# Two cross-attention layers with a routed-expert block and a block-quantised feed-forward

A Trainium2 kernel in raw Bass, and a series of changes to it. Each change is traced through the code, then its result is given.

The kernel keeps the residual stream of 16 batches of 112 tokens in `X` and runs two attention layers, an expert block after the first and a block-quantised feed-forward after the second. In each layer a first loop projects keys and queries into fp16 high and low parts and stores them to `kscr` and `qscr`; a second loop reloads them with `load_kq` into two alternating buffer sets and overlaps the row maxima of batch `g + 1` with the exponentials and value sums of batch `g`. The sync queue issues the DMAs, PE does the matmuls and transposes, ACT the exponentials and copies, and DVE the maxima, norms, routing and quantisation. Counting semaphores order the engines, several of them given a head start by `pe.sem_inc`. Most dependent DVE operations go through `Chain.link`, which increments `s_dch` and at once waits for the exact count.

## The inputs

The reference program's inputs, by name, type and shape:

~~~text
x: float32 [16, 112, 256]
ctx_1024: float32 [16, 375, 256]
L0_xattn_Wq: float32 [256, 256]
L0_xattn_bq: float32 [256]
L0_xattn_Wk: float32 [256, 256]
L0_xattn_bk: float32 [256]
L0_xattn_Wv: float32 [256, 256]
L0_xattn_bv: float32 [256]
L0_xattn_Wo: float32 [256, 256]
L0_xattn_bo: float32 [256]
L0_ffn_classifier_weight: float32 [40, 256]
L0_ffn_e_score_correction_bias: float32 [40]
L0_ffn_gate_up_proj: float32 [40, 256, 256]
L0_ffn_down_proj: float32 [32, 256, 128]
L1_xattn_Wq: float32 [256, 256]
L1_xattn_bq: float32 [256]
L1_xattn_Wk: float32 [256, 256]
L1_xattn_bk: float32 [256]
L1_xattn_Wv: float32 [256, 256]
L1_xattn_bv: float32 [256]
L1_xattn_Wp: float32 [256, 256]
L1_xattn_bp: float32 [256]
L1_ffn_w_gate: float32 [704, 256]
L1_ffn_w_up: float32 [704, 256]
L1_ffn_w_down: float32 [256, 704]
~~~

## The kernel

This version passes the check below.

~~~python
import numpy as np
import concourse.bass as bass
from concourse import mybir
from contextlib import ExitStack
F32 = mybir.dt.float32
F16 = mybir.dt.float16
U32 = mybir.dt.uint32
ALU = mybir.AluOpType
ACT = mybir.ActivationFunctionType
AX_X = mybir.AxisListType.X
B, S, D = 16, 112, 256
M = 375
KC = 125
NJ = M // KC
H, HD = 16, 16
C2 = D // 128
PAIRS = H // 2
GT, GI = 4, 4
ER, EZ, TOPK, EI = 32, 8, 6, 128
ET = ER + EZ
ESCALE = 2.5
CH = 4
CB = B // CH
CT = CB * S
FI = 704
FCH = [128] * 5 + [64]
EPS = 1e-5
PRED = 1.0 - 2.0 ** -22
MAGIC = 1.5 * 2.0 ** 22
class Chain:
    def __init__(self, eng, sem):
        self.eng, self.sem, self.base, self.i, self.per, self.k = eng, sem, 0, None, 0, 0
    def enter(self, i, per):
        self.i, self.per, self.k = i, per, 0
    def leave(self, trips):
        assert self.k == self.per, f"{self.k} links in a pass, not {self.per}"
        self.base += trips * self.per
        self.i, self.k = None, 0
    def link(self, ins):
        ins.then_inc(self.sem, 1)
        self.k += 1
        if self.i is None:
            self.base += 1
            self.k = 0
            self.eng.wait_ge(self.sem, self.base)
        else:
            self.eng.wait_ge(self.sem, self.i * self.per + (self.base + self.k))
def build(nc, x, ctxT, attn, wc, ebias, wgu, wdn, fg, fu, fd, out):
    ctx = ExitStack()
    with ctx:
        def sb(name, shape, dt=F32):
            return ctx.enter_context(nc.sbuf_tensor(name, shape, dt))
        def sem(name):
            return ctx.enter_context(nc.semaphore(name))
        kscr = nc.dram_tensor("kscr", (B, 2, D, M), F16, kind="Internal").ap()
        qscr = nc.dram_tensor("qscr", (B, 2, D, S), F16, kind="Internal").ap()
        X = sb("X", [S, B * D])
        ident = sb("ident", [128, 128])
        ident16 = sb("ident16", [128, 128], F16)
        wq = [sb(f"wq{l}", [128, C2, D]) for l in (0, 1)]
        wk = [sb(f"wk{l}", [128, C2, D]) for l in (0, 1)]
        wv = [sb(f"wv{l}", [128, C2, D]) for l in (0, 1)]
        wo = [sb(f"wo{l}", [128, GT, D]) for l in (0, 1)]
        bqk = [sb(f"bqk{l}", [128, 2 * C2]) for l in (0, 1)]
        bvb = [sb(f"bvb{l}", [128, D]) for l in (0, 1)]
        ctx_sb = [sb(f"ctx{p}", [128, C2, M]) for p in (0, 1)]
        stats = sb("stats", [128, 6])
        mv2 = sb("mv2", [128, 2])
        junk = sb("junk", [128, 1])
        mv = sb("mv", [128, 2 * B])
        var, nt, rstd = (sb(n, [128, B]) for n in ("var", "nt", "rstd"))
        xn = [sb(f"xn{p}", [128, D]) for p in (0, 1)]
        xT = [sb(f"xT{p}", [128, C2, S]) for p in (0, 1)]
        ksp = [sb(f"ksp{p}", [128, 2, C2, M], F16) for p in (0, 1)]
        qsp = [sb(f"qsp{p}", [128, 2, C2, S], F16) for p in (0, 1)]
        Kp = [sb(f"Kp{p}", [128, PAIRS, M], F16) for p in (0, 1)]
        Qz = [sb(f"Qz{p}", [128, PAIRS, 2, S], F16) for p in (0, 1)]
        Vx = [sb(f"Vx{p}", [128, NJ, H, 32]) for p in (0, 1)]
        Pr = [sb(f"Pr{p}", [128, NJ, H, S]) for p in (0, 1)]
        ext = sb("ext", [128, H])
        mm16 = sb("mm16", [128, 2 * H], F16)
        mT = sb("mT", [128, S], F16)
        den = sb("den", [128, GT, S])
        On = sb("On", [128, GT, S])
        xT2 = sb("xT2", [128, C2, B * S])
        wc_sb = sb("wc_sb", [128, C2, ET])
        eb_sb = sb("eb_sb", [128, ET])
        W = sb("W", [128, B * ET])
        rt = sb("rt", [128, 8, ET])
        r8 = sb("r8", [128, 8])
        rs = sb("rs", [128, 4])
        wgu_sb = [sb(f"wgu{p}", [128, C2, 2 * EI]) for p in (0, 1)]
        wdn_sb = [sb(f"wdn{p}", [128, D]) for p in (0, 1)]
        gs = [sb(f"gs{p}", [128, CT]) for p in (0, 1)]
        hE = [sb(f"hE{p}", [128, CT]) for p in (0, 1)]
        wraw = sb("wraw", [128, 6 * D])
        fgT = sb("fgT", [128, C2, FI])
        fuT = sb("fuT", [128, C2, FI])
        fdT = sb("fdT", [128, 6, D])
        sg = sb("sg", [128, FI])
        hf = sb("hf", [128, FI])
        qh = sb("qh", [128, FI])
        xq = sb("xq", [128, D])
        xqT = sb("xqT", [128, C2, S])
        hT = sb("hT", [128, 6, S])
        rc6 = sb("rc6", [128, 96])
        amax = sb("amax", [128, 96])
        sc6 = sb("sc6", [128, 96])
        spare = Pr[0][:, :, :, :].rearrange("r j h q -> r (j h q)")
        qr, qc, wqu = (spare[:, 6 * D * n:6 * D * (n + 1)] for n in range(3))
        ps = ctx.enter_context(nc.psum_tensor("ps", [128, 8, 512], F32))
        s_w = sem("s_w")
        s_id = sem("s_id")
        s_ms = sem("s_ms")
        s_wo = sem("s_wo")
        s_dch = sem("s_dch")
        s_mv = sem("s_mv")
        s_moe = sem("s_moe")
        s_ctx = [sem(f"s_ctx{p}") for p in (0, 1)]
        s_xn, s_tx, s_xT = sem("s_xn"), sem("s_tx"), sem("s_xT")
        s_km, s_qm = sem("s_km"), sem("s_qm")
        s_kh, s_kl, s_qh, s_ql = sem("s_kh"), sem("s_kl"), sem("s_qh"), sem("s_ql")
        s_kst = [sem(f"s_kst{p}") for p in (0, 1)]
        s_kq = [sem(f"s_kq{p}") for p in (0, 1)]
        s_vc = [sem(f"s_vc{p}") for p in (0, 1)]
        s_sq, s_mx, s_mm, s_mt, s_mT = sem("s_sq"), sem("s_mx"), sem("s_mm"), sem("s_mt"), sem("s_mT")
        s_fl = sem("s_fl")
        s_vm, s_ve = sem("s_vm"), sem("s_ve")
        s_st, s_ex = sem("s_st"), sem("s_ex")
        s_av, s_on, s_ym, s_y = sem("s_av"), sem("s_on"), sem("s_ym"), sem("s_y")
        s_rxn, s_rt, s_rxT, s_lg, s_lx, s_re = (sem(n) for n in ("s_rxn", "s_rt", "s_rxT", "s_lg", "s_lx", "s_re"))
        s_rT2, s_xe = sem("s_rT2"), sem("s_xe")
        s_ew = [sem(f"s_ew{p}") for p in (0, 1)]
        s_gu, s_si, s_he, s_yd, s_ya = (sem(n) for n in ("s_gu", "s_si", "s_he", "s_yd", "s_ya"))
        s_fw = sem("s_fw")
        s_fq, s_ft, s_fe = sem("s_fq"), sem("s_ft"), sem("s_fe")
        s_zm = sem("s_zm")
        s_zx, s_zt, s_zT = sem("s_zx"), sem("s_zt"), sem("s_zT")
        s_zg, s_zs, s_zh, s_zht, s_zhT, s_zd, s_zy = (sem(n) for n in (
            "s_zg", "s_zs", "s_zh", "s_zht", "s_zhT", "s_zd", "s_zy"))
        s_out = sem("s_out")
        block = ctx.enter_context(nc.Block())
        NW = 2 * 5 + 2 * 0 + 1 + 2
        def kslot(s):
            return (0, 0, 1)[s]
        def qslot(s):
            return (0, 1, 0)[s]
        @block.sync
        def _(sp):
            sp.dma_start(X[:, :].rearrange("q (b d) -> q b d", b=B), x.rearrange("b q d -> q b d")).then_inc(s_w, 16)
            for l in (0, 1):
                a = attn[l]
                for dst, src in ((wq[l], a["wq"]), (wk[l], a["wk"]), (wv[l], a["wv"])):
                    sp.dma_start(dst[:, :, :], src.rearrange("(c p) o -> p c o", p=128)).then_inc(s_w, 16)
                sp.dma_start(bqk[l][:, :], a["bqk"]).then_inc(s_w, 16)
                sp.dma_start(bvb[l][:, :], a["bv"].partition_broadcast(128)).then_inc(s_w, 16)
            sp.dma_start(wc_sb[:, :, :], wc.rearrange("(c p) o -> p c o", p=128)).then_inc(s_w, 16)
            sp.dma_start(eb_sb[:, :], ebias.partition_broadcast(128)).then_inc(s_w, 16)
            sp.wait_ge(s_ms, 2)
            for l in (0, 1):
                for i in range(GI):
                    sp.dma_start(wo[l][32 * i:32 * i + HD, :, :],
                                 attn[l]["wo"].rearrange("(t i d) o -> i d t o", t=GT, i=GI)[i]).then_inc(s_wo, 16)
                sp.dma_start(wo[l][HD:HD + 1, 0, :], attn[l]["bo"]).then_inc(s_wo, 16)
            for l in (0, 1):
                def load_ctx(b, par, sems, free, val):
                    sp.wait_ge(free, val)
                    sp.dma_start(ctx_sb[par][:, :, :],
                                 ctxT[bass.ds(b, 1)].rearrange("b (c p) m -> p (b c) m", p=128)).then_inc(sems[par], 16)
                if l == 1:
                    sp.wait_ge(s_moe, 1)
                with sp.Fori(0, B // 2) as i:
                    for par in (0, 1):
                        load_ctx(i * 2 + par, par, s_ctx, s_km, i * 2 + (B * l + par + 1))
                    for par in (0, 1):
                        n = i * 2 + (B * l + par + 1)
                        for s_part in (s_kh, s_kl, s_qh, s_ql):
                            sp.wait_ge(s_part, n)
                        sp.dma_start(kscr[bass.ds(i * 2 + par, 1)].rearrange("b s (c p) m -> p (b s c) m", p=128),
                                     ksp[par][:, :, :, :].rearrange("p s c m -> p (s c) m")).then_inc(s_kst[par], 16)
                        sp.dma_start(qscr[bass.ds(i * 2 + par, 1)].rearrange("b s (c p) m -> p (b s c) m", p=128),
                                     qsp[par][:, :, :, :].rearrange("p s c m -> p (s c) m")).then_inc(s_kst[par], 16)
                for par in (0, 1):
                    sp.wait_ge(s_kst[par], 32 * (B // 2) * (l + 1))
                def load_kq(b, par):
                    sp.dma_start(ctx_sb[par][:, :, :],
                                 ctxT[bass.ds(b, 1)].rearrange("b (c p) m -> p (b c) m", p=128)).then_inc(s_vc[par], 16)
                    for s in range(3):
                        kd = kscr[bass.ds(b, 1), kslot(s)].rearrange("b (p r) m -> r (b p) m", r=32)
                        sp.dma_start(Kp[par][32 * s:32 * s + 32, :, :], kd).then_inc(s_kq[par], 16)
                        for a in (0, 1):
                            qd = qscr[bass.ds(b, 1), qslot(s)].rearrange("b (p a r) m -> a r (b p) m", a=2, r=HD)[a]
                            r0 = 32 * s + HD * a
                            sp.dma_start(Qz[par][r0:r0 + HD, :, a, :], qd).then_inc(s_kq[par], 16)
                sp.wait_ge(s_mv, 7)
                def flatten(g, par):
                    sp.wait_ge(s_mT, g + 1)
                    for part in (0, 1):
                        sp.dma_start(Qz[par][96 + part:97 + part, :, :, :].rearrange("o p a q -> o (p a) q"),
                                     mT[H * part:H * part + H, :]).then_inc(s_fl, 16)
                load_kq(0, 0)
                load_kq(1, 1)
                flatten(B * l, 0)
                with sp.Fori(0, B // 2 - 1) as i:
                    for par in (0, 1):
                        flatten(i * 2 + (B * l + par + 1), 1 - par)
                        sp.wait_ge(s_av, i * 2 + (B * l + par + 2))
                        load_kq(i * 2 + (par + 2), par)
                flatten(B * l + B - 1, 1)
                if l == 0:
                    with sp.Fori(0, ER // 2) as i:
                        for par in (0, 1):
                            sp.wait_ge(s_yd, i * (2 * CH) + (CH * (par + 1)))
                            e = i * 2 + par
                            sp.dma_start(wgu_sb[par][:, :, :], wgu[bass.ds(e, 1)].rearrange(
                                "e (c p) o -> p (e c) o", p=128)).then_inc(s_ew[par], 16)
                            sp.dma_start(wdn_sb[par][:, :], wdn[bass.ds(e, 1)].rearrange(
                                "e p o -> p (e o)")).then_inc(s_ew[par], 16)
            for n, w in enumerate((fg, fu)):
                if n >= 1:
                    sp.wait_ge(s_fq, n)
                sp.dma_start(wraw[:, 0:5 * D].rearrange("p (t d) -> p t d", d=D),
                             w[0:640, :].rearrange("(t p) d -> p t d", p=128)).then_inc(s_fw, 16)
                sp.dma_start(wraw[0:64, 5 * D:6 * D], w[640:704, :]).then_inc(s_fw, 16)
            sp.wait_ge(s_fq, 2)
            sp.dma_start(wraw[:, 0:2 * FI].rearrange("p (t d) -> p t d", d=FI),
                         fd.rearrange("(t p) d -> p t d", p=128)).then_inc(s_fw, 16)
            with sp.Fori(0, B) as i:
                sp.wait_ge(s_zy, i + 1)
                sp.dma_start(out[bass.ds(i, 1)].rearrange("b q d -> q (b d)"), X[:, bass.ds(i * D, D)]).then_inc(s_out, 16)
            sp.wait_ge(s_out, 16 * B)
        @block.gpsimd
        def _(pool):
            nc.gpsimd.memset(wo[0][:, :, :], 0.0).then_inc(s_ms, 1)
            nc.gpsimd.memset(wo[1][:, :, :], 0.0).then_inc(s_ms, 1)
            nc.gpsimd.memset(ident[:, :], 0.0).then_inc(s_id, 1)
            nc.gpsimd.memset(ident16[:, :], 0.0).then_inc(s_id, 1)
            pool.wait_ge(s_id, 2)
            for m in (ident, ident16):
                nc.gpsimd.affine_select(out=m[:, :], in_=m[:, :], compare_op=ALU.not_equal, fill=1.0, base=0,
                                        pattern=[[-1, 128]], channel_multiplier=1).then_inc(s_id, 1)
        @block.tensor
        def _(pe):
            mm = nc.tensor.matmul
            pe.wait_ge(s_w, 16 * 13)
            pe.wait_ge(s_id, 4)
            pe.wait_ge(s_wo, 16 * 10)
            pe.wait_ge(s_ms, 2)
            pe.wait_ge(s_mv, 7)
            pe.sem_inc(s_km, 2)
            pe.sem_inc(s_av, 1)
            pe.sem_inc(s_mx, 2)
            pe.sem_inc(s_ex, 2)
            for l in (0, 1):
                g0 = B * l
                if l == 1:
                    pe.wait_ge(s_moe, 1)
                with pe.Fori(0, B // 2) as i:
                    for par in (0, 1):
                        n = i * 2 + (g0 + par + 1)
                        pe.wait_ge(s_ctx[par], i * 16 + 16 * (B // 2 * l + 1))
                        pe.wait_ge(s_kl, i * 2 + (g0 + par))
                        for m in range(C2):
                            for c in range(C2):
                                last = mm(ps[:, 2 * par + m, 0:M], wk[l][:, c, 128 * m:128 * m + 128],
                                          ctx_sb[par][:, c, :], start=(c == 0), stop=(c == C2 - 1))
                        last.then_inc(s_km, 1)
                        pe.wait_ge(s_xn, n)
                        for c in range(C2):
                            last = nc.tensor.transpose(ps[:, 6 + par, c * S:(c + 1) * S],
                                                       xn[par][0:S, 128 * c:128 * c + 128], ident[0:S, 0:S])
                        last.then_inc(s_tx, 1)
                        pe.wait_ge(s_xT, n)
                        for m in range(C2):
                            for c in range(C2):
                                last = mm(ps[:, 4 + par, m * S:(m + 1) * S], wq[l][:, c, 128 * m:128 * m + 128],
                                          xT[par][:, c, :], start=(c == 0), stop=(c == C2 - 1))
                        last.then_inc(s_qm, 1)
                pe.wait_ge(s_ql, g0 + B)
                pe.wait_ge(s_kl, g0 + B)
                pe.wait_ge(s_kh, g0 + B)
                pe.wait_ge(s_qh, g0 + B)
                def score_rows(g, par, h):
                    pe.wait_ge(s_mx, g * H + (h + 1))
                    last = mm(ps[0:S, h % 2, 0:M], Qz[par][0:96, h // 2, h % 2, :], Kp[par][0:96, h // 2, :],
                              start=True, stop=True)
                    last.then_inc(s_sq, 1)
                def score_cols(g, par, t, j):
                    k = NJ * t + j
                    pe.wait_ge(s_ex, g * (NJ * GT) + (k + 1))
                    for u in (0, 1):
                        p = 2 * t + u
                        last = mm(ps[0:KC, 2 + k % 2, u * 2 * S:(u + 1) * 2 * S], Kp[par][0:98, p, j * KC:(j + 1) * KC],
                                  Qz[par][0:98, p, :, :].rearrange("r a q -> r (a q)"), start=True, stop=True)
                    last.then_inc(s_st, 1)
                def sum_values(g, par, t):
                    pe.wait_ge(s_ex, g * (NJ * GT) + (NJ * (t + 1) + 2))
                    if t == 0:
                        pe.wait_ge(s_ve, g + 1)
                        pe.wait_ge(s_on, g)
                    for j in range(NJ):
                        for q in range(GI):
                            h = GI * t + q
                            last = mm(ps[32 * q:32 * q + 32, 4, t * S:(t + 1) * S], Vx[par][0:KC, j, h, :],
                                      Pr[par][0:KC, j, h, :], start=(j == 0), stop=(j == NJ - 1))
                    if t == GT - 1:
                        last.then_inc(s_av, 1)
                def turn_maxima(g):
                    pe.wait_ge(s_mm, g + 1)
                    nc.tensor.transpose(ps[0:2 * H, 6, 256:256 + S // 2].bitcast(F16), mm16[0:S, :],
                                        ident16[0:S, 0:S]).then_inc(s_mt, 1)
                def project_values(g, par, n2):
                    pe.wait_ge(s_vc[par], n2)
                    pe.wait_ge(s_mT, g + 1)
                    for j in range(NJ):
                        for c in range(C2):
                            last = mm(ps[0:KC, 5 + j // 2, (j % 2) * D:(j % 2 + 1) * D],
                                      ctx_sb[par][:, c, j * KC:(j + 1) * KC], wv[l][:, c, :],
                                      start=(c == 0), stop=(c == C2 - 1))
                    last.then_inc(s_vm, 1)
                def project_out(g):
                    pe.wait_ge(s_on, g + 1)
                    if not (isinstance(g, int) and g == 0):
                        pe.wait_ge(s_y, g)
                    for t in range(GT):
                        last = mm(ps[0:S, 7, 0:D], On[:, t, :], wo[l][:, t, :], start=(t == 0), stop=(t == GT - 1))
                    last.then_inc(s_ym, 1)
                def batch(g, par, n2, more, n2next):
                    pe.wait_ge(s_fl, g * 32 + 32)
                    for t in range(GT):
                        for j in range(NJ + 1):
                            if j == 0 and t == 0 and more:
                                pe.wait_ge(s_kq[1 - par], n2next * 9)
                            if more:
                                score_rows(g + 1, 1 - par, GT * t + j)
                            if j < NJ:
                                score_cols(g, par, t, j)
                        if t >= 1:
                            sum_values(g, par, t - 1)
                    sum_values(g, par, GT - 1)
                    if more:
                        turn_maxima(g + 1)
                        project_values(g + 1, 1 - par, n2next)
                    project_out(g)
                half = B // 2 * l
                pe.wait_ge(s_kq[0], 16 * 9 * (half + 1))
                for h in range(H):
                    score_rows(g0, 0, h)
                turn_maxima(g0)
                project_values(g0, 0, 16 * (half + 1))
                with pe.Fori(0, B // 2 - 1) as i:
                    batch(i * 2 + g0, 0, None, True, i * 16 + 16 * (half + 1))
                    batch(i * 2 + (g0 + 1), 1, None, True, i * 16 + 16 * (half + 2))
                batch(g0 + B - 2, 0, None, True, 16 * (half + B // 2))
                batch(g0 + B - 1, 1, None, False, None)
                if l == 0:
                    with pe.Fori(0, B // 2) as i:
                        for par in (0, 1):
                            n = i * 2 + (par + 1)
                            pe.wait_ge(s_rxn, n)
                            pe.wait_ge(s_rT2, n - 1)
                            for c in range(C2):
                                last = nc.tensor.transpose(ps[:, par, c * S:(c + 1) * S],
                                                           xn[par][0:S, 128 * c:128 * c + 128], ident[0:S, 0:S])
                            last.then_inc(s_rt, 1)
                            pe.wait_ge(s_rxT, n)
                            for c in range(C2):
                                last = mm(ps[0:S, 2 + par, 0:ET], xT[par][:, c, :], wc_sb[:, c, :],
                                          start=(c == 0), stop=(c == C2 - 1))
                            last.then_inc(s_lg, 1)
                    pe.wait_ge(s_re, B)
                    pe.wait_ge(s_rT2, B)
                    pe.sem_inc(s_yd, 2 * CH)
                    pe.sem_inc(s_he, 1)
                    def up(n, par, c):
                        k = c % 2
                        for half_, bank in ((0, 0), (1, 2)):
                            for q in range(C2):
                                last = mm(ps[:, bank + k, 0:CT], wgu_sb[par][:, q, EI * half_:EI * half_ + EI],
                                          xT2[:, q, c * CT:(c + 1) * CT], start=(q == 0), stop=(q == C2 - 1))
                        last.then_inc(s_gu, 1)
                    def down(n, par, c):
                        k = c % 2
                        pe.wait_ge(s_he, n + 2)
                        pe.wait_ge(s_ya, n)
                        for v in range(CB):
                            last = mm(ps[0:S, 4 + 2 * k + v // 2, (v % 2) * D:(v % 2 + 1) * D],
                                      hE[k][:, v * S:(v + 1) * S], wdn_sb[par][:, :], start=True, stop=True)
                        last.then_inc(s_yd, 1)
                    with pe.Fori(0, ER // 2) as i:
                        for par in (0, 1):
                            pe.wait_ge(s_ew[par], i * 32 + 32)
                            for c in range(CH):
                                n = i * (2 * CH) + (par * CH + c)
                                pe.wait_ge(s_he, n)
                                up(n, par, c)
                                if c >= 1:
                                    down(i * (2 * CH) + (par * CH + c - 1), par, c - 1)
                            down(i * (2 * CH) + (par * CH + CH - 1), par, CH - 1)
            k = 0
            for w, dst in ((0, fgT), (1, fuT), (2, fdT)):
                pe.wait_ge(s_fq, w + 1)
                for a in range(6 if w < 2 else 2):
                    for c in range(C2 if w < 2 else 6):
                        if k >= 2:
                            pe.wait_ge(s_fe, k - 1)
                        if w < 2:
                            src, r, n = wqu[0:FCH[a], a * D + 128 * c:a * D + 128 * c + 128], 128, FCH[a]
                        else:
                            src, r, n = wqu[:, a * FI + 128 * c:a * FI + 128 * c + FCH[c]], FCH[c], 128
                        nc.tensor.transpose(ps[0:r, k % 2, 0:n], src, ident[0:n, 0:n]).then_inc(s_ft, 1)
                        k += 1
            pe.wait_ge(s_fe, k)
            def gate_up(i):
                pe.wait_ge(s_zx, i + 1)
                for c in range(C2):
                    last = nc.tensor.transpose(ps[:, 4, c * S:(c + 1) * S], xq[0:S, 128 * c:128 * c + 128], ident[0:S, 0:S])
                last.then_inc(s_zt, 1)
                pe.wait_ge(s_zT, i + 1)
                pe.wait_ge(s_zm, i)
                for w, bank in ((fgT, 0), (fuT, 2)):
                    for half_ in (0, 1):
                        for c in range(C2):
                            last = mm(ps[0:S, bank + half_, 0:FI // 2], xqT[:, c, :],
                                      w[:, c, half_ * (FI // 2):(half_ + 1) * (FI // 2)],
                                      start=(c == 0), stop=(c == C2 - 1))
                last.then_inc(s_zg, 1)
            def ffn_down(i):
                pe.wait_ge(s_zh, i + 1)
                for c in range(6):
                    last = nc.tensor.transpose(ps[0:FCH[c], 5 + c // 3, (c % 3) * S:(c % 3 + 1) * S],
                                               qh[0:S, 128 * c:128 * c + FCH[c]], ident[0:S, 0:S])
                last.then_inc(s_zht, 1)
                pe.wait_ge(s_zhT, i * 3 + 3)
                for c in range(6):
                    last = mm(ps[0:S, 7, 0:D], hT[0:FCH[c], c, :], fdT[0:FCH[c], c, :], start=(c == 0), stop=(c == 5))
                last.then_inc(s_zd, 1)
            gate_up(0)
            with pe.Fori(0, B - 1) as i:
                gate_up(i + 1)
                ffn_down(i)
            ffn_down(B - 1)
        @block.scalar
        def _(act):
            A = nc.scalar.activation
            for l in (0, 1):
                g0 = B * l
                if l == 0:
                    act.wait_ge(s_w, 16 * 13)
                else:
                    act.wait_ge(s_moe, 1)
                with act.Fori(0, B // 2) as i:
                    for par in (0, 1):
                        n = i * 2 + (g0 + par + 1)
                        act.wait_ge(s_km, n + 2)
                        act.wait_ge(s_kst[par], i * 32 + 32 * (B // 2 * l))
                        for m in range(C2):
                            last = A(ksp[par][:, 0, m, :], ps[:, 2 * par + m, 0:M], ACT.Identity, bias=bqk[l][:, 2 + m:3 + m])
                        last.then_inc(s_kh, 1)
                        act.wait_ge(s_tx, n)
                        A(xT[par][:, :, :].rearrange("p c q -> p (c q)"), ps[:, 6 + par, 0:C2 * S], ACT.Copy).then_inc(s_xT, 1)
                        act.wait_ge(s_qm, n)
                        for m in range(C2):
                            last = A(qsp[par][:, 0, m, :], ps[:, 4 + par, m * S:(m + 1) * S], ACT.Identity,
                                     bias=bqk[l][:, m:m + 1])
                        last.then_inc(s_qh, 1)
                scale = 0.25 if l == 0 else -0.25
                def exps(g, par):
                    for t in range(GT):
                        for j in range(NJ):
                            k = NJ * t + j
                            act.wait_ge(s_st, g * (NJ * GT) + (k + 1))
                            A(Pr[par][0:KC, j, GI * t:GI * t + GI, :].rearrange("r h q -> r (h q)"),
                              ps[0:KC, 2 + k % 2, 0:GI * S], ACT.Exp, scale=scale).then_inc(s_ex, 1)
                with act.Fori(0, B // 2) as i:
                    for par in (0, 1):
                        g = i * 2 + (g0 + par)
                        act.wait_ge(s_av, g)
                        exps(g, par)
                if l == 0:
                    with act.Fori(0, B // 2) as i:
                        for par in (0, 1):
                            n = i * 2 + (par + 1)
                            act.wait_ge(s_rt, n)
                            A(xT[par][:, :, :].rearrange("p c q -> p (c q)"), ps[:, par, 0:C2 * S], ACT.Copy).then_inc(s_rxT, 1)
                            for c in range(C2):
                                last = A(xT2[:, c, bass.ds((i * 2 + par) * S, S)], ps[:, par, c * S:(c + 1) * S], ACT.Copy)
                            last.then_inc(s_rT2, 1)
                            act.wait_ge(s_lx, n)
                            A(rt[0:S, 1, :], rt[0:S, 0, :], ACT.Exp).then_inc(s_xe, 1)
                    with act.Fori(0, ER // 2) as i:
                        for c2 in range(2 * CH):
                            n = i * (2 * CH) + c2
                            k = c2 % 2
                            act.wait_ge(s_gu, n + 1)
                            act.wait_ge(s_he, n)
                            A(gs[k][:, :], ps[:, k, 0:CT], ACT.Silu).then_inc(s_si, 1)
            k = 0
            for w, dst in ((0, fgT), (1, fuT), (2, fdT)):
                for a in range(6 if w < 2 else 2):
                    for c in range(C2 if w < 2 else 6):
                        act.wait_ge(s_ft, k + 1)
                        if w < 2:
                            o, r, n = dst[:, c, 128 * a:128 * a + FCH[a]], 128, FCH[a]
                        else:
                            o, r, n = dst[0:FCH[c], c, 128 * a:128 * a + 128], FCH[c], 128
                        A(o, ps[0:r, k % 2, 0:n], ACT.Copy).then_inc(s_fe, 1)
                        k += 1
            def gate(i):
                act.wait_ge(s_zt, i + 1)
                A(xqT[:, :, :].rearrange("p c q -> p (c q)"), ps[:, 4, 0:C2 * S], ACT.Copy).then_inc(s_zT, 1)
                act.wait_ge(s_zg, i + 1)
                A(sg[0:S, :].rearrange("p (a b) -> p a b", a=2), ps[0:S, 0:2, 0:FI // 2], ACT.Silu).then_inc(s_zs, 1)
            def turned(i):
                act.wait_ge(s_zht, i + 1)
                A(hT[:, 0:3, :].rearrange("p c q -> p (c q)"), ps[:, 5, 0:3 * S], ACT.Copy).then_inc(s_zhT, 1)
                A(hT[:, 3:5, :].rearrange("p c q -> p (c q)"), ps[:, 6, 0:2 * S], ACT.Copy).then_inc(s_zhT, 1)
                A(hT[0:64, 5, :], ps[0:64, 6, 2 * S:3 * S], ACT.Copy).then_inc(s_zhT, 1)
            gate(0)
            with act.Fori(0, B - 1) as i:
                gate(i + 1)
                turned(i)
            turned(B - 1)
        @block.vector
        def _(dve):
            V = nc.vector
            ch = Chain(dve, s_dch)
            def hold():
                V.memset(junk[:, :], 0.0)
            def norms():
                with dve.Fori(0, B) as i:
                    ch.enter(i, 3)
                    ch.link(V.bn_stats(stats[0:S, :], X[:, bass.ds(i * D, D)]))
                    hold()
                    ch.link(V.bn_aggr(mv2[0:S, :], stats[0:S, :]))
                    ch.link(V.tensor_copy(mv[0:S, bass.ds(i * 2, 2)], mv2[0:S, :]))
                ch.leave(B)
                mva = mv[0:S, :].rearrange("p (b e) -> p b e", e=2)
                ch.link(V.tensor_scalar(var[0:S, :], mva[:, :, 1], EPS, None, ALU.add))
                ch.link(V.tensor_scalar(nt[0:S, :].bitcast(U32), var[0:S, :].bitcast(U32), 1, None, ALU.logical_shift_right))
                ch.link(V.tensor_scalar(rstd[0:S, :].bitcast(U32), nt[0:S, :].bitcast(U32), -1.0, float(0x5F3759DF),
                                        ALU.mult, ALU.add))
                for _ in range(4):
                    ch.link(V.tensor_tensor(nt[0:S, :], rstd[0:S, :], rstd[0:S, :], ALU.mult))
                    ch.link(V.tensor_tensor(nt[0:S, :], nt[0:S, :], var[0:S, :], ALU.mult))
                    ch.link(V.tensor_scalar(nt[0:S, :], nt[0:S, :], -0.5, 1.5, ALU.mult, ALU.add))
                    ch.link(V.tensor_tensor(rstd[0:S, :], rstd[0:S, :], nt[0:S, :], ALU.mult))
            def layer_norm(b, dst):
                return V.tensor_scalar(dst[0:S, :], X[:, bass.ds(b * D, D)], mv[0:S, bass.ds(b * 2, 1)],
                                       rstd[0:S, bass.ds(b, 1)], ALU.subtract, ALU.mult)
            def quantise(p, src, dst, nb):
                n = 16 * nb
                blk = lambda t: t[0:p, 0:n].rearrange("p (b e) -> p b e", e=16)
                scb = sc6[0:p, 0:nb].rearrange("p (b o) -> p b o", o=1).broadcast_to([p, nb, 16])
                rcb = rc6[0:p, 0:nb].rearrange("p (b o) -> p b o", o=1).broadcast_to([p, nb, 16])
                ch.link(V.tensor_reduce(amax[0:p, 0:nb], blk(src), AX_X, ALU.max, apply_absolute_value=True))
                ch.link(V.tensor_scalar(sc6[0:p, 0:nb], amax[0:p, 0:nb], 1.0 / 6.0, 1e-12, ALU.mult, ALU.max))
                ch.link(V.reciprocal(rc6[0:p, 0:nb], sc6[0:p, 0:nb]))
                ch.link(V.tensor_tensor(blk(qr), blk(src), rcb, ALU.mult))
                ch.link(V.tensor_scalar(qc[0:p, 0:n].bitcast(U32), qr[0:p, 0:n].bitcast(U32), 0x7F800000, None,
                                        ALU.bitwise_and))
                ch.link(V.tensor_scalar(qc[0:p, 0:n], qc[0:p, 0:n], 1.0, MAGIC, ALU.max, ALU.mult))
                ch.link(V.scalar_tensor_tensor(qr[0:p, 0:n], qr[0:p, 0:n], PRED, qc[0:p, 0:n], ALU.mult, ALU.add))
                ch.link(V.tensor_tensor(qr[0:p, 0:n], qr[0:p, 0:n], qc[0:p, 0:n], ALU.subtract))
                return V.tensor_tensor(blk(dst), blk(qr), scb, ALU.mult)
            for p in (0, 1):
                V.memset(Vx[p][:, :, :, :], 1.0).then_inc(s_mv, 1)
                V.memset(Qz[p][:, :, :, :], 0.0).then_inc(s_mv, 1)
                V.memset(Kp[p][96:128, :, :], 1.0).then_inc(s_mv, 1)
            V.memset(wraw[64:128, 5 * D:6 * D], 0.0).then_inc(s_mv, 1)
            dve.wait_ge(s_mv, 7)
            dve.wait_ge(s_w, 16 * 13)
            for l in (0, 1):
                g0 = B * l
                norms()
                with dve.Fori(0, B // 2) as i:
                    for par in (0, 1):
                        n = i * 2 + (g0 + par + 1)
                        dve.wait_ge(s_tx, n - 1)
                        layer_norm(i * 2 + par, xn[par]).then_inc(s_xn, 1)
                        dve.wait_ge(s_kh, n)
                        for m in range(C2):
                            last = V.scalar_tensor_tensor(ksp[par][:, 1, m, :], ps[:, 2 * par + m, 0:M],
                                                          bqk[l][:, 2 + m:3 + m], ksp[par][:, 0, m, :], ALU.add, ALU.subtract)
                        last.then_inc(s_kl, 1)
                        dve.wait_ge(s_qh, n)
                        for m in range(C2):
                            last = V.scalar_tensor_tensor(qsp[par][:, 1, m, :], ps[:, 4 + par, m * S:(m + 1) * S],
                                                          bqk[l][:, m:m + 1], qsp[par][:, 0, m, :], ALU.add, ALU.subtract)
                        last.then_inc(s_ql, 1)
                red = ALU.max if l == 0 else ALU.min
                def maxima(g):
                    for h in range(H):
                        dve.wait_ge(s_sq, g * H + (h + 1))
                        ins = V.tensor_reduce(ext[0:S, h:h + 1], ps[0:S, h % 2, 0:M], AX_X, red)
                        ins.then_inc(s_mx, 1)
                    dve.wait_ge(s_mx, g * H + (H + 2))
                    ch.link(V.tensor_scalar(mm16[0:S, 0:H], ext[0:S, :], -1.0, None, ALU.mult))
                    V.scalar_tensor_tensor(mm16[0:S, H:2 * H], ext[0:S, :], -1.0, mm16[0:S, 0:H],
                                           ALU.mult, ALU.subtract).then_inc(s_mm, 1)
                def maxima_out(g):
                    dve.wait_ge(s_mt, g + 1)
                    if not (isinstance(g, int) and g == 0):
                        dve.wait_ge(s_fl, g * 32)
                    V.tensor_copy(mT[0:2 * H, :], ps[0:2 * H, 6, 256:256 + S // 2].bitcast(F16)).then_inc(s_mT, 1)
                def values_out(g, par):
                    dve.wait_ge(s_vm, g + 1)
                    for j in range(NJ):
                        last = V.tensor_tensor(Vx[par][0:KC, j, :, 0:HD],
                                               ps[0:KC, 5 + j // 2, (j % 2) * D:(j % 2 + 1) * D].rearrange("r (h d) -> r h d", d=HD),
                                               bvb[l][0:KC, :].rearrange("r (h d) -> r h d", d=HD), ALU.add)
                    last.then_inc(s_ve, 1)
                def normalise(g):
                    dve.wait_ge(s_av, g + 2)
                    hold()
                    sh = V.stream_shuffle(den[:, :, :].rearrange("r t q -> r (t q)"), ps[:, 4, 0:GT * S],
                                          [HD + r % HD for r in range(32)])
                    ch.link(sh)
                    dn = den[:, :, :].rearrange("r t q -> r (t q)")
                    ch.link(V.reciprocal(dn, dn))
                    V.tensor_tensor(On[:, :, :].rearrange("r t q -> r (t q)"), ps[:, 4, 0:GT * S], dn, ALU.mult).then_inc(s_on, 1)
                def residual(g, b):
                    dve.wait_ge(s_ym, g + 1)
                    xb = X[:, bass.ds(b * D, D)]
                    V.tensor_tensor(xb, xb, ps[0:S, 7, 0:D], ALU.add).then_inc(s_y, 1)
                def batch(g, b, par, more):
                    if more:
                        maxima(g + 1)
                    normalise(g)
                    if more:
                        maxima_out(g + 1)
                        values_out(g + 1, 1 - par)
                    residual(g, b)
                maxima(g0)
                maxima_out(g0)
                values_out(g0, 0)
                with dve.Fori(0, B // 2 - 1) as i:
                    ch.enter(i, 6)
                    batch(i * 2 + g0, i * 2, 0, True)
                    batch(i * 2 + (g0 + 1), i * 2 + 1, 1, True)
                ch.leave(B // 2 - 1)
                batch(g0 + B - 2, B - 2, 0, True)
                batch(g0 + B - 1, B - 1, 1, False)
                dve.wait_ge(s_y, g0 + B)
                if l == 0:
                    norms()
                    with dve.Fori(0, B // 2) as i:
                        ch.enter(i, 2 * 20)
                        for par in (0, 1):
                            n = i * 2 + (par + 1)
                            layer_norm(i * 2 + par, xn[par]).then_inc(s_rxn, 1)
                            dve.wait_ge(s_lg, n)
                            lg, p_, bi, gt, eq, cu, mk, c2 = (rt[0:S, q, :] for q in range(8))
                            ch.link(V.tensor_reduce(rs[0:S, 0:1], ps[0:S, 2 + par, 0:ET], AX_X, ALU.max))
                            V.tensor_scalar(lg, ps[0:S, 2 + par, 0:ET], rs[0:S, 0:1], None, ALU.subtract).then_inc(s_lx, 1)
                            dve.wait_ge(s_xe, n)
                            ch.link(V.tensor_reduce(rs[0:S, 1:2], p_, AX_X, ALU.add))
                            ch.link(V.reciprocal(rs[0:S, 1:2], rs[0:S, 1:2]))
                            ch.link(V.tensor_scalar(p_, p_, rs[0:S, 1:2], None, ALU.mult))
                            ch.link(V.tensor_tensor(bi, p_, eb_sb[0:S, :], ALU.add))
                            hold()
                            ch.link(V.max(r8[0:S, :], bi))
                            least = r8[0:S, TOPK - 1:TOPK]
                            ch.link(V.tensor_scalar(gt, bi, least, None, ALU.is_gt))
                            ch.link(V.tensor_reduce(rs[0:S, 2:3], gt, AX_X, ALU.add))
                            ch.link(V.tensor_scalar(eq, bi, least, None, ALU.is_equal))
                            src, step = eq, 1
                            while step < ET:
                                dst = (cu, c2)[(step.bit_length() - 1) % 2]
                                V.tensor_copy(dst[:, 0:step], src[:, 0:step])
                                ch.link(V.tensor_tensor(dst[:, step:ET], src[:, step:ET], src[:, 0:ET - step], ALU.add))
                                src, step = dst, 2 * step
                            ch.link(V.tensor_scalar(cu, src, rs[0:S, 2:3], float(TOPK), ALU.add, ALU.is_le))
                            ch.link(V.tensor_tensor(eq, eq, cu, ALU.mult))
                            ch.link(V.tensor_tensor(mk, gt, eq, ALU.add))
                            wb = W[0:S, bass.ds((i * 2 + par) * ET, ET)]
                            ch.link(V.scalar_tensor_tensor(wb, p_, ESCALE, mk, ALU.mult, ALU.mult))
                            ch.link(V.tensor_reduce(rs[0:S, 2:3], W[0:S, bass.ds((i * 2 + par) * ET + ER, EZ)], AX_X, ALU.add))
                            xb = X[:, bass.ds((i * 2 + par) * D, D)]
                            V.scalar_tensor_tensor(xb, xn[par][0:S, :], rs[0:S, 2:3], xb, ALU.mult, ALU.add).then_inc(s_re, 1)
                            dve.wait_ge(s_re, n)
                    ch.leave(B // 2)
                    def add_experts(n, e, c):
                        k = c % 2
                        dve.wait_ge(s_yd, n + (1 + 2 * CH))
                        for v in range(CB):
                            b = CB * c + v
                            xb = X[:, b * D:(b + 1) * D]
                            last = V.scalar_tensor_tensor(xb, ps[0:S, 4 + 2 * k + v // 2, (v % 2) * D:(v % 2 + 1) * D],
                                                          W[0:S, bass.ds(e + b * ET, 1)], xb, ALU.mult, ALU.add)
                        last.then_inc(s_ya, 1)
                    V.memset(rs[:, 3:4], 0.0).then_inc(s_ya, 1)
                    with dve.Fori(0, ER // 2) as i:
                        for par in (0, 1):
                            for c in range(CH):
                                n = i * (2 * CH) + (par * CH + c)
                                k = c % 2
                                dve.wait_ge(s_si, n + 1)
                                dve.wait_ge(s_yd, n + (2 * CH - 1))
                                V.tensor_tensor(hE[k][:, :], gs[k][:, :], ps[:, 2 + k, 0:CT], ALU.mult).then_inc(s_he, 1)
                                if c >= 1:
                                    add_experts(i * (2 * CH) + (par * CH + c - 1), i * 2 + par, c - 1)
                            add_experts(i * (2 * CH) + (par * CH + CH - 1), i * 2 + par, CH - 1)
                    dve.wait_ge(s_ya, ER * CH + 1)
                    V.memset(rs[:, 3:4], 0.0).then_inc(s_moe, 1)
            for w in range(3):
                dve.wait_ge(s_fw, (32, 64, 80)[w])
                if w >= 1:
                    dve.wait_ge(s_ft, (0, 12, 24)[w])
                quantise(128, wraw, wqu, (96, 96, 88)[w]).then_inc(s_fq, 1)
            dve.wait_ge(s_fe, 36)
            def quantise_x(i):
                ch.link(layer_norm(i, xn[0]))
                if not (isinstance(i, int) and i == 0):
                    dve.wait_ge(s_zt, i)
                quantise(S, xn[0], xq, D // 16).then_inc(s_zx, 1)
            def ffn(i, more):
                dve.wait_ge(s_zs, i + 1)
                hm = V.tensor_tensor(hf[0:S, :].rearrange("p (a b) -> p a b", a=2),
                                     sg[0:S, :].rearrange("p (a b) -> p a b", a=2), ps[0:S, 2:4, 0:FI // 2], ALU.mult)
                hm.then_inc(s_zm, 1)
                dve.wait_ge(s_zm, i + 1)
                quantise(S, hf, qh, FI // 16).then_inc(s_zh, 1)
                if more:
                    quantise_x(i + 2)
                dve.wait_ge(s_zd, i + 1)
                xb = X[:, bass.ds(i * D, D)]
                V.tensor_tensor(xb, xb, ps[0:S, 7, 0:D], ALU.add).then_inc(s_zy, 1)
            norms()
            quantise_x(0)
            quantise_x(1)
            with dve.Fori(0, B - 2) as i:
                ch.enter(i, 8 + 1 + 8)
                ffn(i, True)
            ch.leave(B - 2)
            ffn(B - 2, False)
            ffn(B - 1, False)
def kernel(**inputs):
    import concourse.bacc as bacc
    from concourse.bass_utils import run_bass_kernel_spmd
    nc = bacc.Bacc("TRN2", target_bir_lowering=False, num_devices=1)
    arrays = {}
    def give(name, a):
        a = np.ascontiguousarray(a)
        arrays[name] = a
        return nc.dram_tensor(name, a.shape, mybir.dt.from_np(a.dtype), kind="ExternalInput").ap()
    g = {k: np.asarray(v) for k, v in inputs.items()}
    attn = []
    for l, wo in ((0, "o"), (1, "p")):
        p = f"L{l}_xattn_"
        bias = np.stack([g[p + "bq"][:128], g[p + "bq"][128:], g[p + "bk"][:128], g[p + "bk"][128:]], axis=1)
        attn.append({"wq": give(f"wq_{l}", g[p + "Wq"].T), "wk": give(f"wk_{l}", g[p + "Wk"].T),
                     "wv": give(f"wv_{l}", g[p + "Wv"].T), "wo": give(f"wo_{l}", g[p + "W" + wo].T),
                     "bqk": give(f"bqk_{l}", bias), "bv": give(f"bv_{l}", g[p + "bv"]),
                     "bo": give(f"bo_{l}", g[p + "b" + wo].reshape(1, D))})
    args = [give("x_in", g["x"]), give("ctxT", g["ctx_1024"].transpose(0, 2, 1)), attn,
            give("wc", g["L0_ffn_classifier_weight"].T), give("ebias", g["L0_ffn_e_score_correction_bias"]),
            give("wgu", g["L0_ffn_gate_up_proj"][:ER].transpose(0, 2, 1)),
            give("wdn", g["L0_ffn_down_proj"].transpose(0, 2, 1)),
            give("fg", g["L1_ffn_w_gate"]), give("fu", g["L1_ffn_w_up"]), give("fd", g["L1_ffn_w_down"])]
    out = nc.dram_tensor("out", (B, S, D), F32, kind="ExternalOutput").ap()
    build(nc, *args, out)
    r = run_bass_kernel_spmd(nc, [arrays], core_ids=[0])
    return r.results[0]["out"]
~~~

## The check

Each version is built for the chip and then run in the instruction-level simulator with its race detector on. The run must end, and the outputs must be finite and agree with the reference within bounds. A version can fail by a data race (a PSUM bank conflict among them), a semaphore race, a deadlock, NaN or inf, wrong values, a read of memory that it has not written, or a refusal by the build. The simulator fills memory that was never written with NaN and refuses most reads of bytes that still belong to an earlier tile.

## Change 1, to the kernel above

~~~diff
--- before.py
+++ after.py
@@ -612,7 +612,6 @@
                     last.then_inc(s_ve, 1)
                 def normalise(g):
                     dve.wait_ge(s_av, g + 2)
-                    hold()
                     sh = V.stream_shuffle(den[:, :, :].rearrange("r t q -> r (t q)"), ps[:, 4, 0:GT * S],
                                           [HD + r % HD for r in range(32)])
                     ch.link(sh)
@@ -658,7 +657,6 @@
                             ch.link(V.reciprocal(rs[0:S, 1:2], rs[0:S, 1:2]))
                             ch.link(V.tensor_scalar(p_, p_, rs[0:S, 1:2], None, ALU.mult))
                             ch.link(V.tensor_tensor(bi, p_, eb_sb[0:S, :], ALU.add))
-                            hold()
                             ch.link(V.max(r8[0:S, :], bi))
                             least = r8[0:S, TOPK - 1:TOPK]
                             ch.link(V.tensor_scalar(gt, bi, least, None, ALU.is_gt))
~~~

The change removes the `hold()` before `stream_shuffle` in `normalise` and the one before `V.max` in the routing loop. Two things are to be checked: whether `stream_shuffle` reads PSUM bank 4 and writes `den` only after the accesses it depends on have finished, and whether `V.max` reads `bi` only after the `tensor_tensor` that writes it has completed.

`normalise(g)` now goes from `dve.wait_ge(s_av, g + 2)` straight to `stream_shuffle`. `s_av` holds 1 from `pe.sem_inc(s_av, 1)` and gains 1 per batch from the last matmul of `sum_values`. Matmuls complete in program order, so `g + 2` means that all 48 of batch `g` are in bank 4. Within a layer the next writer of that bank, `sum_values` of batch `g + 1`, waits for `s_on` at `g + 1`. The last reader of `den` is the multiply into `On` of batch `g - 1`, which raises `s_on` to `g`; `pe.wait_ge(s_on, g)` precedes the sums of batch `g`, so the `s_av` wait covers that reader too.

`bi` is written by the 5th link of a routing half, the 25th of the pass in the second half. `link` then waits for `i * 40` plus the base plus 5 or 25, and only links raise `s_dch`, each waited for at once. `V.max` therefore starts after that write. `hold()` was no link, so 20 links per half and 6 per attention pass still match `ch.enter`.

Verdict: it passes the check.

Result: the version passed the check.

## Change 2, to the kernel above

~~~diff
--- before.py
+++ after.py
@@ -475,7 +475,7 @@
                 with act.Fori(0, B // 2) as i:
                     for par in (0, 1):
                         g = i * 2 + (g0 + par)
-                        act.wait_ge(s_av, g)
+                        act.wait_ge(s_av, g + 1)
                         exps(g, par)
                 if l == 0:
                     with act.Fori(0, B // 2) as i:
@@ -493,7 +493,7 @@
                             n = i * (2 * CH) + c2
                             k = c2 % 2
                             act.wait_ge(s_gu, n + 1)
-                            act.wait_ge(s_he, n)
+                            act.wait_ge(s_he, n + 1)
                             A(gs[k][:, :], ps[:, k, 0:CT], ACT.Silu).then_inc(s_si, 1)
             k = 0
             for w, dst in ((0, fgT), (1, fuT), (2, fdT)):
~~~

The change raises by one the value of `s_av` that the scalar engine awaits before `exps`, and likewise that of `s_he` before each `Silu`. Two things are to be checked: whether `s_he` can reach `n + 1` without anything that depends on `Silu` number `n`, and whether `s_av` can reach `g + 1` without anything that depends on `exps(g, par)`.

`s_he` starts with 1 from `pe.sem_inc(s_he, 1)` and gains 1 per product into `hE`. The value `n + 1` therefore means that products 0 to `n - 1` are done, and for `n = 0` the head start suffices. Product `n - 1` waits for `s_si` at `n`, which is `Silu` number `n - 1`, and for `s_yd` at `n + 6`; with the head start of 8 that is downs 0 to `n - 3`. `add_experts` calls ahead of it on DVE need downs up to `n - 2`, which need products up to `n - 2`. None of these uses `Silu` number `n`, so the count arrives.

`s_av` likewise starts with 1, so `g + 1` means that `sum_values` of batch `g - 1` is finished. Its last part waits for `s_ex` at `(g - 1) * 12 + 14`; less the 2 given by `pe.sem_inc(s_ex, 2)` that is `12 * g` exponentials, all from batches before `g`. PE issues every `score_cols` of batch `g` later, and matmuls complete in order, so the first `s_st` wait in `exps(g, par)` already implies the raised value.

Verdict: it passes the check.

Result: the version passed the check.

## Change 3, to the kernel above

~~~diff
--- before.py
+++ after.py
@@ -531,7 +531,7 @@
                 with dve.Fori(0, B) as i:
                     ch.enter(i, 3)
                     ch.link(V.bn_stats(stats[0:S, :], X[:, bass.ds(i * D, D)]))
-                    hold()
+                    V.memset(mv2[0:S, :], 0.0)
                     ch.link(V.bn_aggr(mv2[0:S, :], stats[0:S, :]))
                     ch.link(V.tensor_copy(mv[0:S, bass.ds(i * 2, 2)], mv2[0:S, :]))
                 ch.leave(B)
~~~

The change replaces the `hold()` between `bn_stats` and `bn_aggr` in `norms` with a memset of `mv2[0:S, :]`. Two things are to be checked: whether the memset's write of `mv2` is ordered before the write of `mv2` by `bn_aggr`, and whether the memset comes after the preceding pass's `tensor_copy` has read `mv2`.

In the first pass of the first `norms()` the chain's base is 0, so the link around `bn_stats` waits for `s_dch` at 1. The memset of `mv2[0:S, :]` follows that wait; it stands outside `ch.link` and carries no `then_inc`. `bn_aggr` comes next with no wait between, so what it is known to follow is `bn_stats`, not the memset. Both write the same two floats on 112 partitions. The Trainium skill (VectorE: DVE Perf Modes) calls the DRAIN between Vector operations a start-to-start gap and not a data-visibility fence, so queue order does not show that the memset's write has landed. The wait in `bn_aggr`'s own link comes after both. `hold()` lacked an increment too, but it wrote `junk`, which `bn_aggr` does not touch.

The `tensor_copy` of pass `i - 1` is a link that waits for `3 * i` above the base before pass `i` begins, so the memset does come after that read. The two unordered writes of `mv2` already make a data race in pass 0.

Verdict: it fails with a data race.

Result: the version failed with a data race.

~~~text
RaceCondition: Single-core race (core 0)
WRITE(mv2) without proper synchronization with prior op WRITE(mv2) which is DVE instruction #9, but this WRITE is only synchronized with DVE instructions through #8.
Prior Instruction I-2898 : DVE Memset wait:S[s_dch]>=R[DVE_tmp_2895] out=[dt.float32@mv2_set:[[2, 112], [1, 2]]] mode=Const constant=0 
Current Instruction I-2899 : DVE BNStatsAggregate out=[dt.float32@mv2_set:[[2, 112], [1, 2]]] in=[dt.float32@stats_set:[[6, 112], [1, 6]]]  update:S[s_dch]++1
~~~

## Change 4, on top of change 1

~~~diff
--- before.py
+++ after.py
@@ -531,7 +531,6 @@
                 with dve.Fori(0, B) as i:
                     ch.enter(i, 3)
                     ch.link(V.bn_stats(stats[0:S, :], X[:, bass.ds(i * D, D)]))
-                    hold()
                     ch.link(V.bn_aggr(mv2[0:S, :], stats[0:S, :]))
                     ch.link(V.tensor_copy(mv[0:S, bass.ds(i * 2, 2)], mv2[0:S, :]))
                 ch.leave(B)
@@ -612,6 +611,7 @@
                     last.then_inc(s_ve, 1)
                 def normalise(g):
                     dve.wait_ge(s_av, g + 2)
+                    hold()
                     sh = V.stream_shuffle(den[:, :, :].rearrange("r t q -> r (t q)"), ps[:, 4, 0:GT * S],
                                           [HD + r % HD for r in range(32)])
                     ch.link(sh)
@@ -657,6 +657,7 @@
                             ch.link(V.reciprocal(rs[0:S, 1:2], rs[0:S, 1:2]))
                             ch.link(V.tensor_scalar(p_, p_, rs[0:S, 1:2], None, ALU.mult))
                             ch.link(V.tensor_tensor(bi, p_, eb_sb[0:S, :], ALU.add))
+                            hold()
                             ch.link(V.max(r8[0:S, :], bi))
                             least = r8[0:S, TOPK - 1:TOPK]
                             ch.link(V.tensor_scalar(gt, bi, least, None, ALU.is_gt))
~~~

The change restores the `hold()` calls in `normalise` and before `V.max`, and removes the one between `bn_stats` and `bn_aggr` in `norms`. Two things are to be checked: whether `bn_aggr` reads `stats` only after the write by `bn_stats` has completed, and whether `bn_aggr` writes `mv2` only after the preceding pass's `tensor_copy` has read it.

In `norms` a pass has three links, around `bn_stats`, `bn_aggr` and `tensor_copy`, matching `ch.enter(i, 3)`. The removed `hold()` was a memset of `junk` with no increment, so the count is unchanged. The link around `bn_stats` raises `s_dch` and then waits for `i * 3` plus the base plus 1. Only links raise `s_dch`, and each is waited for before the next, so that value is reached by this very `bn_stats`. `bn_aggr` stands behind the wait and reads finished `stats`.

`mv2` is read by `tensor_copy`, the third link. In pass `i - 1` its wait is for `(i - 1) * 3 + 3`, that is `3 * i` above the base, and it precedes everything in pass `i`, `bn_aggr` included. The same wait, following the link of `bn_aggr`, keeps the next `bn_stats` from overwriting `stats` early. `ch.leave(B)` adds 48, so a later `norms()` starts from the right base. The restored memsets write only `junk` and add no link, so 6 links per attention pass and 40 per routing pass still hold.

Verdict: it passes the check.

Result: the version passed the check.
